# A change to a kernel

A Trainium2 kernel in Tile for eight cores. Each change is traced through the code before it is run; then its result is given, and at the end why.

## The inputs

From the reference program:

~~~python
kernel_name = 'mk_seq_postln_d1_jaxref_r4_1df04d'
~~~

The reference program's inputs, by name, type and shape, before any split over the cores:

~~~text
L0_attn_hidden: bfloat16 [8, 2048, 256]
L0_attn_Wk: bfloat16 [256, 256]
L0_attn_Wv: bfloat16 [256, 256]
L0_attn_Wr: bfloat16 [256, 256]
L0_attn_Wo: bfloat16 [256, 256]
L0_attn_time_decay: bfloat16 [256]
L0_attn_time_first: bfloat16 [256]
L0_attn_time_mix_key: bfloat16 [256]
L0_attn_time_mix_value: bfloat16 [256]
L0_attn_time_mix_receptance: bfloat16 [256]
L0_ffn_ln1_g: bfloat16 [256]
L0_ffn_ln1_b: bfloat16 [256]
L0_ffn_w1: bfloat16 [1024, 256]
L0_ffn_b1: bfloat16 [1024]
L0_ffn_ln2_g: bfloat16 [1024]
L0_ffn_ln2_b: bfloat16 [1024]
L0_ffn_w2: bfloat16 [256, 1024]
L0_ffn_b2: bfloat16 [256]
~~~

## The kernel

This version passes the check below.

~~~python
from concourse import mybir
from concourse.masks import make_identity
F32 = mybir.dt.float32
BF = mybir.dt.bfloat16
AF = mybir.ActivationFunctionType
OP = mybir.AluOpType
AX = mybir.AxisListType
ENG = mybir.EngineType
P = 128
T = 2048
D = 256
HF = 1024
C = 512
NCH = T // C
JT = C // P
EPS = 1e-5
NEG = -1e38
def input_shard_spec():
    return {"L0_attn_hidden": (("core_a", "core_b", "hbm"), None, None)}
def kernel(tc, ins, outs):
    nc = tc.nc
    out = outs[0]
    x = ins["L0_attn_hidden"]
    V, S, G, PE = nc.vector, nc.scalar, nc.gpsimd, nc.tensor
    from contextlib import ExitStack
    with ExitStack() as es:
        cst = es.enter_context(tc.sbuf_pool(name="cst", bufs=1))
        wk = es.enter_context(tc.sbuf_pool(name="wk", bufs=2))
        pp = es.enter_context(tc.psum_pool(name="pp", bufs=2))
        def ps(tag):
            return pp.tile([P, 512], F32, name=tag, tag=tag)
        every = [nc.dram_tensor(f"ev{c}", [8, P, JT * D], BF) for c in range(NCH)]
        cc = es.enter_context(
            tc.collective(replica_groups=[list(range(8))], shared_outs=[e[:, :, :] for e in every], sems=NCH)
        )
        es.enter_context(tc.manual_schedule(engines={ENG.Activation}))
        def row(n, k):
            return ins["L0_" + n][:].rearrange("(k p) -> k p", p=P)
        xt = [cst.tile([P, JT, D], BF, name=f"xt{c}") for c in range(NCH)]
        def ldx(c):
            nc.sync.dma_start(out=xt[c][:], in_=x[0, c * C:(c + 1) * C, :].rearrange("(j p) d -> p j d", p=P))
        idb = cst.tile([P, P], BF, name="idb")
        make_identity(nc, idb[:])
        wr_, wk_, wv_, wo_ = (cst.tile([P, 2, D], BF, name=n) for n in ("wr", "wk", "wv", "wo"))
        def ldw(eng, t, n):
            eng.dma_start(out=t[:], in_=ins["L0_attn_" + n][:, :].rearrange("(k p) d -> p k d", p=P))
        vra = cst.tile([10, P], BF, name="vra")
        vrb = cst.tile([28, P], BF, name="vrb")
        off = {}
        r0 = 0
        for n, k in (("attn_time_mix_receptance", 2), ("attn_time_mix_key", 2), ("attn_time_mix_value", 2),
                     ("attn_time_decay", 2), ("attn_time_first", 2)):
            off[n] = r0
            r0 += k
        def ldv(eng, n):
            eng.dma_start(out=vra[off[n]:off[n] + 2, :], in_=row(n, 2))
        w1n = cst.tile([P, 8, D], BF, name="w1n")
        w2n = cst.tile([P, 2, HF], BF, name="w2n")
        b2b = cst.tile([P, D], BF, name="b2b")
        ldx(0)
        ldw(nc.scalar, wk_, "Wk")
        ldv(nc.scalar, "attn_time_mix_key")
        ldv(nc.sync, "attn_time_mix_value")
        ldv(nc.sync, "attn_time_mix_receptance")
        ldv(nc.scalar, "attn_time_decay")
        ldv(nc.scalar, "attn_time_first")
        ldw(nc.scalar, wv_, "Wv")
        nc.sync.dma_start(out=w1n[:], in_=ins["L0_ffn_w1"][:, :].rearrange("(a p) d -> p a d", p=P))
        ldw(nc.sync, wr_, "Wr")
        nc.sync.dma_start(out=w2n[:], in_=ins["L0_ffn_w2"][:, :].rearrange("(a p) f -> p a f", p=P))
        ldx(1)
        r0 = 0
        for n, k in (("ffn_ln1_g", 2), ("ffn_ln1_b", 2), ("ffn_b1", 8), ("ffn_ln2_g", 8), ("ffn_ln2_b", 8)):
            nc.gpsimd.dma_start(out=vrb[r0:r0 + k, :], in_=row(n, k))
            off[n] = 10 + r0
            r0 += k
        ldx(2)
        ldx(3)
        ldw(nc.sync, wo_, "Wo")
        nc.sync.dma_start(out=b2b[:], in_=ins["L0_ffn_b2"][:].rearrange("(o d) -> o d", o=1).broadcast_to([P, D]))
        idf = cst.tile([P, P], F32, name="idf")
        V.tensor_copy(idf[:], idb[:])
        nib = cst.tile([P, P], BF, name="nib")
        V.tensor_scalar(nib[:], idb[:], -1.0, None, op0=OP.mult)
        mhalf = cst.tile([P, JT], F32, name="mhalf")
        V.memset(mhalf[:], -0.5)
        onesf = cst.tile([P, P], F32, name="onesf")
        V.memset(onesf[:], 1.0 / (HF * D))
        onesb = cst.tile([P, P], BF, name="onesb")
        V.memset(onesb[:], 1.0 / HF)
        xT = cst.tile([P, 2, T + 1], BF, name="xT")
        V.memset(xT[:, :, 0:1], 0.0)
        mx = [cst.tile([P, T + 1], BF, name=f"mx{i}") for i in range(2)]
        den = [cst.tile([P, T + 1], BF, name=f"den{i}") for i in range(2)]
        num = [cst.tile([P, T + 1], BF, name=f"num{i}") for i in range(2)]
        for i in range(2):
            V.memset(den[i][:, 0:1], 0.0)
            V.memset(num[i][:, 0:1], 0.0)
        def tload(c, dve=False):
            p = pp.tile([P, 2, C], BF, name="ptr", tag="misc")
            for k in range(2):
                for j in range(JT):
                    PE.transpose(p[:, k, j * P:(j + 1) * P], xt[c][:, j, k * P:(k + 1) * P], idb[:])
            dst = xT[:, :, 1 + c * C:1 + (c + 1) * C]
            if dve:
                V.tensor_copy(dst, p[:])
            else:
                S.copy(dst, p[:])
        tload(0, dve=True)
        vec = cst.tile([P, 38], F32, name="vec")
        vecb = cst.tile([P, 38], BF, name="vecb")
        pva = pp.tile([P, 10], BF, name="pva", tag="misc")
        PE.transpose(pva[:], vra[:], idb[:10, :10])
        V.tensor_copy(vec[:, 0:10], pva[:])
        def vcol(n, i):
            return vec[:, off[n] + i:off[n] + i + 1]
        omt = cst.tile([P, 6], F32, name="omt")
        V.tensor_scalar(omt[:], vec[:, 0:6], -1.0, 1.0, op0=OP.mult, op1=OP.add)
        mtf = cst.tile([P, 2], F32, name="mtf")
        V.tensor_scalar(mtf[:], vec[:, 8:10], 0.0, None, op0=OP.min)
        td = cst.tile([P, 2], F32, name="td")
        S.activation(td[:], vec[:, 6:8], AF.Exp)
        V.tensor_scalar(td[:], td[:], -1.0, None, op0=OP.mult)
        mixw = {}
        for n, q, t in (("k", 1, wk_), ("v", 2, wv_), ("r", 0, wr_)):
            a = cst.tile([P, 2, D], BF, name=f"wa_{n}")
            b = cst.tile([P, 2, D], BF, name=f"wb_{n}")
            for k in range(2):
                V.tensor_scalar(a[:, k, :], t[:, k, :], vec[:, 2 * q + k:2 * q + k + 1], None, op0=OP.mult)
                V.tensor_scalar(b[:, k, :], t[:, k, :], omt[:, 2 * q + k:2 * q + k + 1], None, op0=OP.mult)
            mixw[n] = (a, b)
        def proj(n, c, ct, tag):
            p = ps(tag)
            a, b = mixw[n]
            i = 0
            for w, o in ((a, 1), (b, 0)):
                for k in range(2):
                    PE.matmul(p[:], w[:, k, ct * P:(ct + 1) * P], xT[:, k, o + c * C:o + (c + 1) * C],
                              start=(i == 0), stop=(i == 3))
                    i += 1
            return p
        rg = [cst.tile([P, 2, C], BF, name=f"rg{c}") for c in range(NCH)]
        def gate(c):
            for ct in range(2):
                p = proj("r", c, ct, "misc")
                th = wk.tile([P, C], BF, name="th")
                S.activation(th[:], p[:], AF.Tanh, scale=0.5)
                G.tensor_scalar(rg[c][:, ct, :], th[:], 0.5, 0.5, op0=OP.mult, op1=OP.add)
        def front(c, ct):
            o = c * C
            prev, cur = mx[ct][:, o:o + C], mx[ct][:, 1 + o:1 + o + C]
            k_ps = proj("k", c, ct, "k")
            V.tensor_tensor_scan(cur, td[:, ct:ct + 1].to_broadcast([P, C]), k_ps[:],
                                 mx[ct][:, o:o + 1] if c else NEG, op0=OP.add, op1=OP.max)
            if c == 0:
                V.tensor_scalar(mx[ct][:, 0:1], mx[ct][:, 1:2], mtf[:, ct:ct + 1], None, op0=OP.add)
            PE.matmul(k_ps[:], nib[:], prev, start=False, stop=True, skip_group_check=True)
            a = wk.tile([P, C], BF, name="a", bufs=4)
            V.tensor_tensor(a[:], prev, cur, op=OP.subtract)
            qa = wk.tile([P, C], BF, name="qa", bufs=4)
            V.tensor_scalar(qa[:], k_ps[:], vcol("attn_time_first", ct), 40.0, op0=OP.add, op1=OP.min)
            PE.matmul(k_ps[:], idb[:], a[:], start=False, stop=True, skip_group_check=True)
            return dict(k=k_ps, a=a, qa=qa)
        vs = [cst.tile([P, 2, C], BF, name=f"v{c}") for c in range(NCH)]
        def vload(c):
            for ct in range(2):
                v_ps = proj("v", c, ct, "misc")
                S.copy(vs[c][:, ct, :], v_ps[:])
        def expss(c):
            sc = st[c]
            for ct in range(2):
                q = wk.tile([P, C], BF, name="q")
                S.activation(q[:], sc[ct]["qa"][:], AF.Exp)
                sc[ct]["q"] = q
            for ct in range(2):
                e1 = wk.tile([P, C], F32, name="e1")
                S.activation(e1[:], sc[ct]["a"][:], AF.Exp, bias=td[:, ct:ct + 1])
                sc[ct]["e1"] = e1
            for ct in range(2):
                e2 = wk.tile([P, C], BF, name="e2")
                S.activation(e2[:], sc[ct]["k"][:], AF.Exp)
                sc[ct]["e2"] = e2
            o = c * C
            for ct in range(2):
                e1, e2, q, v = sc[ct]["e1"], sc[ct]["e2"], sc[ct]["q"], vs[c][:, ct, :]
                ev = wk.tile([P, C], BF, name="ev")
                G.tensor_tensor(ev[:], e2[:], v, op=OP.mult)
                V.tensor_tensor_scan(den[ct][:, 1 + o:1 + o + C], e1[:], e2[:], den[ct][:, o:o + 1],
                                     op0=OP.mult, op1=OP.add)
                dq = wk.tile([P, C], BF, name="dq")
                G.tensor_tensor(dq[:], den[ct][:, o:o + C], q[:], op=OP.add)
                V.tensor_tensor_scan(num[ct][:, 1 + o:1 + o + C], e1[:], ev[:], num[ct][:, o:o + 1],
                                     op0=OP.mult, op1=OP.add)
                qv = wk.tile([P, C], BF, name="qv")
                G.tensor_tensor(qv[:], q[:], v, op=OP.mult)
                sc[ct].update(dq=dq, qv=qv)
        def mid(c, ct, st):
            o = c * C
            ld = wk.tile([P, C], F32, name="ld")
            S.activation(ld[:], st["dq"][:], AF.Ln)
            rc = wk.tile([P, C], BF, name="rc")
            S.activation(rc[:], ld[:], AF.Exp, scale=-1.0)
            nq = wk.tile([P, C], BF, name="nq")
            V.tensor_tensor(nq[:], st["qv"][:], num[ct][:, o:o + C], op=OP.add)
            rr0 = wk.tile([P, C], BF, name="rr0")
            V.tensor_tensor(rr0[:], nq[:], rg[c][:, ct, :], op=OP.mult)
            rr = wk.tile([P, C], BF, name="rr", bufs=4)
            V.tensor_tensor(rr[:], rr0[:], rc[:], op=OP.mult)
            st["rr"] = rr
        def rsqrt(y, x, n):
            I32 = mybir.dt.int32
            t = wk.tile([P, 8], F32, name="nt")
            V.tensor_scalar(t[:, 0:n].bitcast(I32), x.bitcast(I32), 1, None, op0=OP.logical_shift_right)
            V.tensor_scalar(y.bitcast(I32), t[:, 0:n].bitcast(I32), -1, 0x5F375A00, op0=OP.mult, op1=OP.add)
            for _ in range(3):
                V.tensor_tensor(t[:, 0:n], y, y, op=OP.mult)
                V.scalar_tensor_tensor(t[:, 0:n], t[:, 0:n], -0.5, x, op0=OP.mult, op1=OP.mult)
                V.scalar_tensor_tensor(y, t[:, 0:n], 1.5, y, op0=OP.add, op1=OP.mult)
        C0 = EPS * EPS / (1.0 + EPS)
        def wo_a(c, sts):
            p0s = []
            mv = wk.tile([P, JT, 2], F32, name="mv")
            for h in range(2):
                p0 = ps("misc")
                for jj in range(2):
                    j = 2 * h + jj
                    sl = p0[:, jj * D:(jj + 1) * D]
                    t0 = 1 + c * C + j * P
                    for k in range(2):
                        PE.matmul(sl[:, k * P:(k + 1) * P], xT[:, k, t0:t0 + P], idb[:], start=(k == 0),
                                  stop=False, skip_group_check=True)
                    for k in range(2):
                        PE.matmul(sl, sts[k]["rr"][:, j * P:(j + 1) * P], wo_[:, k, :], start=False, stop=(k == 1),
                                  skip_group_check=True)
                    bs = wk.tile([P, 6], F32, name="bs")
                    V.bn_stats(bs[:], sl)
                    V.bn_aggr(mv[:, j, :], bs[:])
                p0s.append(p0)
            va = wk.tile([P, 2, JT], F32, name="va")
            V.tensor_scalar(va[:, 0, :], mv[:, :, 1], C0, None, op0=OP.add)
            V.tensor_scalar(va[:, 1, :], mv[:, :, 1], EPS, None, op0=OP.add)
            rr_ = wk.tile([P, 2, JT], F32, name="rr_")
            rsqrt(rr_[:].rearrange("p a b -> p (a b)"), va[:].rearrange("p a b -> p (a b)"), 2 * JT)
            a1, r1 = rr_[:, 0, :], rr_[:, 1, :]
            nb = wk.tile([P, JT], F32, name="nb")
            V.scalar_tensor_tensor(nb[:], mv[:, :, 0], -1.0, a1, op0=OP.mult, op1=OP.mult)
            ra = wk.tile([P, JT], F32, name="ra")
            V.tensor_tensor(ra[:], va[:, 0, :], a1, op=OP.mult)
            V.tensor_tensor(ra[:], ra[:], r1, op=OP.mult)
            return p0s, a1, nb, ra
        def wo_b(c, p0s, a1, nb, ra):
            hn = cst.tile([P, JT, D], BF, name="hn", tag="hn", bufs=2)
            xc = cst.tile([P, JT, D], BF, name="xc", tag="xc", bufs=2)
            hT = cst.tile([P, 2, C], BF, name="hT", tag="hT", bufs=2)
            for j in range(JT):
                S.activation(hn[:, j, :], p0s[j // 2][:, (j % 2) * D:(j % 2 + 1) * D], AF.Identity,
                             bias=nb[:, j:j + 1], scale=a1[:, j:j + 1])
            ph = pp.tile([P, 2, C], BF, name="ph", tag="misc")
            for j in range(JT):
                for k in range(2):
                    PE.transpose(ph[:, k, j * P:(j + 1) * P], hn[:, j, k * P:(k + 1) * P], idb[:])
                G.tensor_scalar(xc[:, j, :], hn[:, j, :], ra[:, j:j + 1], 0.0, op0=OP.mult, op1=OP.add)
                G.tensor_tensor(xc[:, j, :], xc[:, j, :], cd[:], op=OP.add)
            S.copy(hT[:], ph[:])
            return hT, xc
        def ffn1(c, hT):
            g = cst.tile([P, 8, C], BF, name="g", tag="g", bufs=2)
            for f in range(8):
                p = ps("f1")
                for k in range(2):
                    PE.matmul(p[:], w1T[:, k, f * P:(f + 1) * P], hT[:, k, :], start=(k == 0), stop=(k == 1))
                S.activation(g[:, f, :], p[:], AF.Gelu, bias=b1p[:, f:f + 1])
            return g
        def ffn2(c, g, xc):
            y = cst.tile([P, JT, D], BF, name="y", tag="y", bufs=2)
            mv = wk.tile([P, JT, 2], F32, name="mv2")
            for j in range(JT):
                p = ps("f2")
                for f in range(8):
                    gs = g[:, f, j * P:(j + 1) * P]
                    PE.matmul(p[:, 0:D + 2], gs, w2c[:, f, :], start=(f == 0), stop=(f == 7), skip_group_check=True)
                    PE.matmul(p[:, 384:512], gs, gs, start=False, stop=(f == 7), skip_group_check=True)
                dg = wk.tile([P, P], F32, name="dg")
                ss = wk.tile([P, 3], F32, name="ss")
                V.scalar_tensor_tensor(dg[:], p[:, 384:512], HF * EPS, idf[:], op0=OP.add, op1=OP.mult,
                                       accum_out=ss[:, 0:1])
                V.scalar_tensor_tensor(ss[:, 1:2], p[:, D:D + 1], p[:, D + 1:D + 2], ss[:, 0:1], op0=OP.mult, op1=OP.add)
                V.tensor_scalar(ss[:, 2:3], ss[:, 1:2], 0.1 * HF * EPS, None, op0=OP.max)
                c1 = wk.tile([P, 1], F32, name="c1")
                G.tensor_tensor(c1[:], ss[:, 2:3], mhalf[:, 0:1], op=OP.pow)
                V.scalar_tensor_tensor(y[:, j, :], p[:, 0:D], c1[:], xc[:, j, :], op0=OP.mult, op1=OP.add)
                bs = wk.tile([P, 6], F32, name="bs2")
                V.bn_stats(bs[:], y[:, j, :])
                V.bn_aggr(mv[:, j, :], bs[:])
            rs = wk.tile([P, JT], F32, name="rs2")
            va = wk.tile([P, JT], F32, name="va2")
            V.tensor_scalar(va[:], mv[:, :, 1], EPS, None, op0=OP.add)
            G.tensor_tensor(rs[:], va[:], mhalf[:], op=OP.pow)
            nb = wk.tile([P, JT], F32, name="nb2")
            V.scalar_tensor_tensor(nb[:], mv[:, :, 0], -1.0, rs[:], op0=OP.mult, op1=OP.mult)
            ob = cst.tile([P, JT * D], BF, name="ob", tag="ob", bufs=2)
            for j in range(JT):
                G.tensor_scalar(ob[:, j * D:(j + 1) * D], y[:, j, :], rs[:, j:j + 1], nb[:, j:j + 1],
                                op0=OP.mult, op1=OP.add)
            inc = cc.remote_dma_broadcast_einops(every[c][:, :, :], ob[:], remote_sem=cc.sems[c], repeat="R p f -> S R p f")
            return inc
        def store(c, inc):
            cc.wait_inc(cc.sems[c], inc, acquire=[every[c][:, :, :]])
            for r in range(8):
                nc.sync.dma_start(out=out[r, c * C:(c + 1) * C, :].rearrange("(j p) d -> p j d", p=P),
                                  in_=every[c][r, :, :].rearrange("p (j d) -> p j d", j=JT))
        st = {}
        def fronts(c):
            st[c] = [front(c, ct) for ct in range(2)]
        def mids(c):
            for ct in range(2):
                mid(c, ct, st[c][ct])
        S.preload_act_table_set("exp_and_others")
        fronts(0)
        vload(0)
        gate(0)
        am = cst.tile([P, 2], F32, name="am")
        junk = wk.tile([P, 2048], BF, name="junk", tag="ta", bufs=1)
        S.activation(junk[:], w1n[:].rearrange("p a d -> p (a d)"), AF.Abs, accum_out=am[:, 0:1])
        S.activation(junk[:], w2n[:].rearrange("p a d -> p (a d)"), AF.Abs, accum_out=am[:, 1:2])
        expss(0)
        tload(1)
        fronts(1)
        vload(1)
        gate(1)
        S.preload_act_table_set("natural_log_exp_and_others")
        mids(0)
        expss(1)
        wo = {0: wo_a(0, st[0])}
        pvb = pp.tile([P, 28], BF, name="pvb", tag="f2")
        PE.transpose(pvb[:], vrb[:], idb[:28, :28])
        V.tensor_copy(vec[:, 10:38], pvb[:])
        V.tensor_copy(vecb[:, 10:38], pvb[:])
        pm = pp.tile([P, 2], F32, name="pm", tag="f2")
        PE.matmul(pm[:], onesf[:], am[:], start=True, stop=True)
        mean = cst.tile([P, 2], F32, name="mean")
        V.tensor_scalar(mean[:], pm[:], 1e-5, None, op0=OP.max)
        isc = cst.tile([P, 2], F32, name="isc")
        V.reciprocal(isc[:], mean[:])
        cmp_ = []
        for i, w in enumerate((w1n, w2n)):
            wf = w[:].rearrange("p a d -> p (a d)")
            a = cst.tile([P, 2048], BF, name="cpa", tag=f"cpa{i}")
            V.tensor_scalar(a[:], wf, isc[:, i:i + 1], 0.5, op0=OP.mult, op1=OP.is_gt)
            b = cst.tile([P, 2048], BF, name="cpb", tag=f"cpb{i}")
            V.tensor_scalar(b[:], wf, isc[:, i:i + 1], -0.5, op0=OP.mult, op1=OP.is_lt)
            cmp_.append((a, b))
        def tern_t(i, dst, src):
            a, b = cmp_[i]
            PE.matmul(dst, a[:, src:src + P], idb[:], start=False, stop=False, skip_group_check=True)
            PE.matmul(dst, b[:, src:src + P], nib[:], start=False, stop=True, skip_group_check=True)
        w1r = cst.tile([P, 2, HF], BF, name="w1r")
        w2r = cst.tile([P, 8, D], BF, name="w2r")
        zb = cst.tile([P, 512], BF, name="zb")
        V.memset(zb[:], 0.0)
        def evac(dst, p, i):
            if i % 2:
                V.tensor_copy(dst, p)
            else:
                S.copy(dst, p)
        for k in range(2):
            for h in range(2):
                p = ps("f2")
                PE.matmul(p[:], idb[:], zb[:], start=True, stop=True, skip_group_check=True)
                for a in range(4):
                    tern_t(0, p[:, a * P:(a + 1) * P], (4 * h + a) * D + k * P)
                evac(w1r[:, k, h * 512:(h + 1) * 512], p[:], k + h)
        for h in range(4):
            p = ps("f2")
            PE.matmul(p[:], idb[:], zb[:], start=True, stop=True, skip_group_check=True)
            for a in range(2):
                for k in range(2):
                    tern_t(1, p[:, a * D + k * P:a * D + (k + 1) * P], k * HF + (2 * h + a) * P)
            evac(w2r[:, 2 * h:2 * h + 2, :].rearrange("p a d -> p (a d)"), p[:], h)
        w1T = cst.tile([P, 2, HF], BF, name="w1T")
        gs1 = cst.tile([P, 2], F32, name="gs1")
        V.tensor_scalar(gs1[:], vec[:, off["ffn_ln1_g"]:off["ffn_ln1_g"] + 2], mean[:, 0:1], (1.0 + EPS) ** -0.5,
                        op0=OP.mult, op1=OP.mult)
        for k in range(2):
            V.tensor_scalar(w1T[:, k, :], w1r[:, k, :], gs1[:, k:k + 1], None, op0=OP.mult)
        pb = pp.tile([P, 8], F32, name="pb", tag="f2")
        ob1 = off["ffn_ln1_b"]
        for f in range(8):
            for k in range(2):
                PE.matmul(pb[:, f:f + 1], w1r[:, k, f * P:(f + 1) * P], vecb[:, ob1 + k:ob1 + k + 1],
                          start=(k == 0), stop=(k == 1))
        b1p = cst.tile([P, 8], F32, name="b1p")
        V.scalar_tensor_tensor(b1p[:], pb[:], mean[:, 0:1], vec[:, off["ffn_b1"]:off["ffn_b1"] + 8],
                               op0=OP.mult, op1=OP.add)
        g32 = cst.tile([P, 8], F32, name="g32")
        V.tensor_scalar(g32[:], vec[:, off["ffn_ln2_g"]:off["ffn_ln2_g"] + 8], mean[:, 1:2], float(HF) ** 0.5,
                        op0=OP.mult, op1=OP.mult)
        w2g = cst.tile([P, 8, D], BF, name="w2g")
        for f in range(8):
            G.tensor_scalar(w2g[:, f, :], w2r[:, f, :], g32[:, f:f + 1], 0.0, op0=OP.mult, op1=OP.add)
        pc = pp.tile([P, 2, D], F32, name="pc", tag="f2")
        lb0 = off["ffn_ln2_b"]
        for f in range(8):
            PE.matmul(pc[:, 1, :], vecb[:, lb0 + f:lb0 + f + 1].to_broadcast([P, P]), w2r[:, f, :],
                      start=(f == 0), stop=(f == 7), skip_group_check=True)
        for f in range(8):
            PE.matmul(pc[:, 0, :], onesb[:], w2g[:, f, :], start=(f == 0), stop=(f == 7), skip_group_check=True)
        cd = cst.tile([P, D], BF, name="cd")
        V.scalar_tensor_tensor(cd[:], pc[:, 1, :], mean[:, 1:2], b2b[:], op0=OP.mult, op1=OP.add)
        cb = cst.tile([P, D], F32, name="cb")
        V.tensor_copy(cb[:], pc[:, 0, :])
        w2c = cst.tile([P, 8, D + 2], BF, name="w2c")
        V.memset(w2c[:, :, D:D + 1], float(HF) ** -0.5)
        V.memset(w2c[:, :, D + 1:D + 2], -float(HF) ** -0.5)
        for f in range(8):
            G.tensor_tensor(w2c[:, f, 0:D], w2g[:, f, :], cb[:], op=OP.subtract)
        hx, g, incs = {}, {}, []
        hx[0] = wo_b(0, *wo[0])
        tload(2)
        vload(2)
        fronts(2)
        mids(1)
        expss(2)
        wo[1] = wo_a(1, st[1])
        S.preload_act_table_set("gelu_and_others")
        g[0] = ffn1(0, hx[0][0])
        hx[1] = wo_b(1, *wo[1])
        gate(2)
        tload(3)
        fronts(3)
        vload(3)
        gate(3)
        incs.append(ffn2(0, g[0], hx[0][1]))
        g[1] = ffn1(1, hx[1][0])
        S.preload_act_table_set("natural_log_exp_and_others")
        mids(2)
        expss(3)
        wo[2] = wo_a(2, st[2])
        incs.append(ffn2(1, g[1], hx[1][1]))
        S.preload_act_table_set("gelu_and_others")
        hx[2] = wo_b(2, *wo[2])
        g[2] = ffn1(2, hx[2][0])
        S.preload_act_table_set("natural_log_exp_and_others")
        mids(3)
        wo[3] = wo_a(3, st[3])
        incs.append(ffn2(2, g[2], hx[2][1]))
        S.preload_act_table_set("gelu_and_others")
        hx[3] = wo_b(3, *wo[3])
        g[3] = ffn1(3, hx[3][0])
        incs.append(ffn2(3, g[3], hx[3][1]))
        for c in range(NCH):
            store(c, incs[c])
~~~

## The check

Each version is built for the chip and then run in the instruction-level simulator with its race detector on. The run must end, and the outputs must be finite and agree with the reference within bounds. A version can fail by a data race, a semaphore race, a deadlock, NaN or inf, wrong values, a read of memory that it has not written, or a refusal by the build. The simulator fills memory that was never written with NaN and refuses most reads of bytes that still belong to an earlier tile. Tile gives a tile its slot at its first write; tiles of one tag take their slots in the order in which the code first writes them, while other ready work may be reordered; a deadlock over slots is found when the kernel is built. The race detector takes semaphore waits and drains, with what follows from them, as order. Queue order serves between TensorE's matmuls and transposes, except in the row-tile case below; on another engine it does not order a compute instruction's write after an earlier compute instruction's read, whatever the distance. It also counts as data races, when nothing orders them, two engines on one PSUM bank and 32-partition quadrant, reads included; two matmuls from different row tiles of one tiling mode into one bank and quadrant; and two Pool instructions in which different Q7 cores both read or both write the same 16 partitions, the cores being counted from each operand's start partition. A wait on an engine's compute instruction covers its earlier compute instructions. Most reads of SBUF or PSUM bytes last written under another tensor's name are refused, padding included.

## Change 1, to the kernel above

~~~diff
--- before.py
+++ after.py
@@ -221,7 +221,7 @@
             p0s = []
             mv = wk.tile([P, JT, 2], F32, name="mv")
             for h in range(2):
-                p0 = ps("misc")
+                p0 = ps("f2" if c < 2 else "misc")
                 for jj in range(2):
                     j = 2 * h + jj
                     sl = p0[:, jj * D:(jj + 1) * D]
@@ -255,7 +255,7 @@
             for j in range(JT):
                 S.activation(hn[:, j, :], p0s[j // 2][:, (j % 2) * D:(j % 2 + 1) * D], AF.Identity,
                              bias=nb[:, j:j + 1], scale=a1[:, j:j + 1])
-            ph = pp.tile([P, 2, C], BF, name="ph", tag="misc")
+            ph = pp.tile([P, 2, C], BF, name="ph", tag="f2" if c < 2 else "misc")
             for j in range(JT):
                 for k in range(2):
                     PE.transpose(ph[:, k, j * P:(j + 1) * P], hn[:, j, k * P:(k + 1) * P], idb[:])
@@ -309,29 +309,36 @@
             for r in range(8):
                 nc.sync.dma_start(out=out[r, c * C:(c + 1) * C, :].rearrange("(j p) d -> p j d", p=P),
                                   in_=every[c][r, :, :].rearrange("p (j d) -> p j d", j=JT))
+        S.preload_act_table_set("exp_and_others")
+        am = cst.tile([P, 2], F32, name="am")
+        junk = wk.tile([P, 2048], BF, name="junk", tag="ta", bufs=1)
+        S.activation(junk[:], w1n[:].rearrange("p a d -> p (a d)"), AF.Abs, accum_out=am[:, 0:1])
+        S.activation(junk[:], w2n[:].rearrange("p a d -> p (a d)"), AF.Abs, accum_out=am[:, 1:2])
+        wraw = [cst.tile([P, 2048], BF, name=f"wraw{i}") for i in range(2)]
+        def raw_t():
+            for k in range(2):
+                p = pp.tile([P, HF], BF, name="pw", tag="f1")
+                for a in range(8):
+                    PE.transpose(p[:, a * P:(a + 1) * P], w1n[:, a, k * P:(k + 1) * P], idb[:])
+                S.copy(wraw[0][:, k * HF:(k + 1) * HF], p[:])
+            for h in range(2):
+                p = pp.tile([P, 4, D], BF, name="pw2", tag="f2")
+                for a in range(4):
+                    f = 4 * h + a
+                    for k in range(2):
+                        PE.transpose(p[:, a, k * P:(k + 1) * P], w2n[:, k, f * P:(f + 1) * P], idb[:])
+                S.copy(wraw[1][:, h * HF:(h + 1) * HF], p[:].rearrange("p a d -> p (a d)"))
         st = {}
         def fronts(c):
             st[c] = [front(c, ct) for ct in range(2)]
         def mids(c):
             for ct in range(2):
                 mid(c, ct, st[c][ct])
-        S.preload_act_table_set("exp_and_others")
         fronts(0)
+        raw_t()
         vload(0)
         gate(0)
-        am = cst.tile([P, 2], F32, name="am")
-        junk = wk.tile([P, 2048], BF, name="junk", tag="ta", bufs=1)
-        S.activation(junk[:], w1n[:].rearrange("p a d -> p (a d)"), AF.Abs, accum_out=am[:, 0:1])
-        S.activation(junk[:], w2n[:].rearrange("p a d -> p (a d)"), AF.Abs, accum_out=am[:, 1:2])
         expss(0)
-        tload(1)
-        fronts(1)
-        vload(1)
-        gate(1)
-        S.preload_act_table_set("natural_log_exp_and_others")
-        mids(0)
-        expss(1)
-        wo = {0: wo_a(0, st[0])}
         pvb = pp.tile([P, 28], BF, name="pvb", tag="f2")
         PE.transpose(pvb[:], vrb[:], idb[:28, :28])
         V.tensor_copy(vec[:, 10:38], pvb[:])
@@ -342,45 +349,24 @@
         V.tensor_scalar(mean[:], pm[:], 1e-5, None, op0=OP.max)
         isc = cst.tile([P, 2], F32, name="isc")
         V.reciprocal(isc[:], mean[:])
-        cmp_ = []
-        for i, w in enumerate((w1n, w2n)):
-            wf = w[:].rearrange("p a d -> p (a d)")
-            a = cst.tile([P, 2048], BF, name="cpa", tag=f"cpa{i}")
-            V.tensor_scalar(a[:], wf, isc[:, i:i + 1], 0.5, op0=OP.mult, op1=OP.is_gt)
-            b = cst.tile([P, 2048], BF, name="cpb", tag=f"cpb{i}")
-            V.tensor_scalar(b[:], wf, isc[:, i:i + 1], -0.5, op0=OP.mult, op1=OP.is_lt)
-            cmp_.append((a, b))
-        def tern_t(i, dst, src):
-            a, b = cmp_[i]
-            PE.matmul(dst, a[:, src:src + P], idb[:], start=False, stop=False, skip_group_check=True)
-            PE.matmul(dst, b[:, src:src + P], nib[:], start=False, stop=True, skip_group_check=True)
-        w1r = cst.tile([P, 2, HF], BF, name="w1r")
-        w2r = cst.tile([P, 8, D], BF, name="w2r")
-        zb = cst.tile([P, 512], BF, name="zb")
-        V.memset(zb[:], 0.0)
-        def evac(dst, p, i):
-            if i % 2:
-                V.tensor_copy(dst, p)
-            else:
-                S.copy(dst, p)
-        for k in range(2):
-            for h in range(2):
-                p = ps("f2")
-                PE.matmul(p[:], idb[:], zb[:], start=True, stop=True, skip_group_check=True)
-                for a in range(4):
-                    tern_t(0, p[:, a * P:(a + 1) * P], (4 * h + a) * D + k * P)
-                evac(w1r[:, k, h * 512:(h + 1) * 512], p[:], k + h)
-        for h in range(4):
-            p = ps("f2")
-            PE.matmul(p[:], idb[:], zb[:], start=True, stop=True, skip_group_check=True)
-            for a in range(2):
-                for k in range(2):
-                    tern_t(1, p[:, a * D + k * P:a * D + (k + 1) * P], k * HF + (2 * h + a) * P)
-            evac(w2r[:, 2 * h:2 * h + 2, :].rearrange("p a d -> p (a d)"), p[:], h)
-        w1T = cst.tile([P, 2, HF], BF, name="w1T")
         gs1 = cst.tile([P, 2], F32, name="gs1")
         V.tensor_scalar(gs1[:], vec[:, off["ffn_ln1_g"]:off["ffn_ln1_g"] + 2], mean[:, 0:1], (1.0 + EPS) ** -0.5,
                         op0=OP.mult, op1=OP.mult)
+        g32 = cst.tile([P, 8], F32, name="g32")
+        V.tensor_scalar(g32[:], vec[:, off["ffn_ln2_g"]:off["ffn_ln2_g"] + 8], mean[:, 1:2], float(HF) ** 0.5,
+                        op0=OP.mult, op1=OP.mult)
+        tern = []
+        for i in (1, 0):
+            a = cst.tile([P, 2048], BF, name="cpa", tag=f"cpa{i}")
+            V.tensor_scalar(a[:], wraw[i][:], isc[:, i:i + 1], 0.5, op0=OP.mult, op1=OP.is_gt)
+            b = cst.tile([P, 2048], BF, name="cpb", tag=f"cpb{i}")
+            V.tensor_scalar(b[:], wraw[i][:], isc[:, i:i + 1], -0.5, op0=OP.mult, op1=OP.is_lt)
+            t = cst.tile([P, 2048], BF, name=f"tern{i}")
+            (G if i else V).tensor_tensor(t[:], a[:], b[:], op=OP.subtract)
+            tern.insert(0, t)
+        w1r = tern[0][:].rearrange("p (k f) -> p k f", k=2)
+        w2r = tern[1][:].rearrange("p (f d) -> p f d", f=8)
+        w1T = cst.tile([P, 2, HF], BF, name="w1T")
         for k in range(2):
             V.tensor_scalar(w1T[:, k, :], w1r[:, k, :], gs1[:, k:k + 1], None, op0=OP.mult)
         pb = pp.tile([P, 8], F32, name="pb", tag="f2")
@@ -392,9 +378,6 @@
         b1p = cst.tile([P, 8], F32, name="b1p")
         V.scalar_tensor_tensor(b1p[:], pb[:], mean[:, 0:1], vec[:, off["ffn_b1"]:off["ffn_b1"] + 8],
                                op0=OP.mult, op1=OP.add)
-        g32 = cst.tile([P, 8], F32, name="g32")
-        V.tensor_scalar(g32[:], vec[:, off["ffn_ln2_g"]:off["ffn_ln2_g"] + 8], mean[:, 1:2], float(HF) ** 0.5,
-                        op0=OP.mult, op1=OP.mult)
         w2g = cst.tile([P, 8, D], BF, name="w2g")
         for f in range(8):
             G.tensor_scalar(w2g[:, f, :], w2r[:, f, :], g32[:, f:f + 1], 0.0, op0=OP.mult, op1=OP.add)
@@ -407,45 +390,53 @@
             PE.matmul(pc[:, 0, :], onesb[:], w2g[:, f, :], start=(f == 0), stop=(f == 7), skip_group_check=True)
         cd = cst.tile([P, D], BF, name="cd")
         V.scalar_tensor_tensor(cd[:], pc[:, 1, :], mean[:, 1:2], b2b[:], op0=OP.mult, op1=OP.add)
-        cb = cst.tile([P, D], F32, name="cb")
-        V.tensor_copy(cb[:], pc[:, 0, :])
+        cb = cst.tile([P, 1, D], BF, name="cb")
+        V.tensor_copy(cb[:, 0, :], pc[:, 0, :])
         w2c = cst.tile([P, 8, D + 2], BF, name="w2c")
         V.memset(w2c[:, :, D:D + 1], float(HF) ** -0.5)
         V.memset(w2c[:, :, D + 1:D + 2], -float(HF) ** -0.5)
-        for f in range(8):
-            G.tensor_tensor(w2c[:, f, 0:D], w2g[:, f, :], cb[:], op=OP.subtract)
-        hx, g, incs = {}, {}, []
-        hx[0] = wo_b(0, *wo[0])
+        V.tensor_tensor(w2c[:, :, 0:D], w2g[:], cb[:].to_broadcast([P, 8, D]), op=OP.subtract)
+        hx, g, incs, wo = {}, {}, [], {}
+        def wos(c):
+            with tc.high_priority():
+                wo[c] = wo_a(c, st[c])
+        tload(1)
+        fronts(1)
+        vload(1)
+        gate(1)
+        expss(1)
+        S.preload_act_table_set("natural_log_exp_and_others")
+        mids(0)
+        wos(0)
         tload(2)
         vload(2)
         fronts(2)
         mids(1)
+        hx[0] = wo_b(0, *wo[0])
         expss(2)
-        wo[1] = wo_a(1, st[1])
+        wos(1)
         S.preload_act_table_set("gelu_and_others")
         g[0] = ffn1(0, hx[0][0])
         hx[1] = wo_b(1, *wo[1])
+        tload(3)
+        vload(3)
         gate(2)
-        tload(3)
+        gate(3)
         fronts(3)
-        vload(3)
-        gate(3)
         incs.append(ffn2(0, g[0], hx[0][1]))
         g[1] = ffn1(1, hx[1][0])
         S.preload_act_table_set("natural_log_exp_and_others")
         mids(2)
         expss(3)
-        wo[2] = wo_a(2, st[2])
+        wos(2)
+        hx[2] = wo_b(2, *wo[2])
+        mids(3)
+        wos(3)
+        S.preload_act_table_set("gelu_and_others")
         incs.append(ffn2(1, g[1], hx[1][1]))
-        S.preload_act_table_set("gelu_and_others")
-        hx[2] = wo_b(2, *wo[2])
         g[2] = ffn1(2, hx[2][0])
-        S.preload_act_table_set("natural_log_exp_and_others")
-        mids(3)
-        wo[3] = wo_a(3, st[3])
+        hx[3] = wo_b(3, *wo[3])
         incs.append(ffn2(2, g[2], hx[2][1]))
-        S.preload_act_table_set("gelu_and_others")
-        hx[3] = wo_b(3, *wo[3])
         g[3] = ffn1(3, hx[3][0])
         incs.append(ffn2(3, g[3], hx[3][1]))
         for c in range(NCH):
~~~

### Trace

1. Hunks in order.
 (a) `wo_a`: `p0` moves from tag "misc" to "f2" for c < 2.
 (b) `wo_b`: `ph` does the same.
 (c) The two `AF.Abs` passes move ahead of `fronts(0)`, and the exp table preload moves up in front of them. New tiles `wraw[0..1]` and `raw_t()`, with PSUM tiles `pw` (tag f1) and `pw2` (tag f2).
 (d) `raw_t()` is called after `fronts(0)`. The chunk 1 calls leave this place, so weight preparation follows `expss(0)`.
 (e) The `cmp_`/`tern_t`/`zb`/`evac` path is removed. `a - b` is formed on Vector or Pool into `tern0`, `tern1`, viewed as `w1r`, `w2r`. `g32` moves up.
 (f) `cb` becomes bf16 [P,1,D], and one Vector subtract fills `w2c`.
 (g) The main sequence is reordered. `wos` wraps `wo_a` in `tc.high_priority()`, and `expss(1)` precedes `mids(0)`.

2. PSUM budget. Tags are misc, k, f1 and f2, two slots each. `pw` is 1024 bf16 = 2048 bytes, and `pw2` is 4*256*2 = 2048 bytes. Each is one bank, so the total stays at eight.

3. Are the `raw_t` indices right?
 - For k=0, a=0 the transpose of `w1n[:, 0, 0:128]` puts w1[r, p] at column r. For k=1, a=7 it lands at `wraw[0]` column 1024+896+r, holding w1[896+r, 128+p]. The view `(k f)` gives `w1r[:, 1, 896+r]`, the value the old path produced from `(4h+a)*D + k*P`.
 - For w2, h=1, a=3, k=1: f=7, source `w2n[:, 1, 896:1024]`, destination h*1024+3*256+128 = 1920, which equals f*D + k*P. The view `(f d)` reads it as `w2r[:, 7, 128:256]`.
 - Both `wraw` tiles are filled, k=0,1 and h=0,1 covering 2048 columns each.

4. Transposes into PSUM. The Trainium skill's PSUM page says a 2-byte transpose writes pairs as words and overwrites without accumulating. Each output here is 128 unit-step elements on a 256-byte boundary, so each element lands at its own address. A flag clear by the next transpose costs nothing, because nothing accumulates in these banks.

5. Ternary values. `a` is w*isc > 0.5 and `b` is w*isc < -0.5, so `a - b` is -1, 0 or 1, exact in bf16. The loop goes i=1, then i=0, with `tern.insert(0, t)`, ending as [t0, t1], so the two views take the right tiles. `isc[:, i:i+1]` matches `am` columns 0 (w1) and 1 (w2). The Pool subtract has SBUF operands only, all starting at partition 0, so each core keeps its own 16 partitions.

6. `w2c` and `cb`. `cb[:, 0, :]` is written from `pc[:, 0, :]`, then broadcast with step 0 over eight rows. Vector reads two SBUF inputs, both from partition 0. The output rows step 258 elements and columns 256, 257 come from the memsets. Does bf16 `cb` break the bounds? Its relative error is about 2^-9 of a column mean far smaller than one `w2g` entry, and the result was already rounded to bf16 in `w2c`. The shift stays well below that existing rounding in aggregate, so this is a small numerical risk.

7. Space. Growth is wraw 8192 + tern 8192 - w1r 4096 - w2r 4096 - zb 1024 - cb 512 = 6656 bytes. The visible sum, padded to 32 bytes, is:
 - cst through `vs` 79200;
 - `hn`, `xc`, `hT`, `g`, `y`, `ob` 36864, to 116064;
 - `am` and `wraw` 8224, to 124288;
 - four [P,2] constants 128 and compares 16384, to 140800;
 - tern 8192, `w1T` 4096, `b1p` 32, `w2g` 4096, `cd`+`cb` 1024, `w2c` 4128, to 162368.
 - wk: big tiles 38912, `dg` 1024, small ones 896, `junk` 4096, making 44928.

 The total is 207296, against about 208 KiB = 212992. It fits by about 5,500 bytes on what is printed.

8. Does `expss(1)` before `mids(0)` deadlock? `dq` and `qv` have two slots each, held by chunk 0 until `mids(0)` reads them. Activation runs in code order: q, e1, e2 of chunk 1, then Ln of `mids(0)`. The chunk 1 exps need slots of q, e1, e2, which are freed by the chunk 0 Pool and Vector work in `expss(0)`. None of them needs a chunk 1 `dq`. Ln then reads the chunk 0 `dq`, which frees the slot for the chunk 1 write on Pool. `mids(0)` needs from Pool only `rg[0]`, `dq(0)` and `qv(0)`, all earlier in the code. The chain has no cycle.

9. The same reorder and data. `mids(0)` reads `num[ct][:, 0:512]`. The chunk 1 scan writes columns 513 to 1024 and reads column 512, so the ranges are disjoint. The chunk 2 and 3 exps follow `mids(1)` and `mids(2)`, so their `dq` slots are free.

10. Slots of f2. The order is pw2, pw2, pvb, pm, pb, pc, p0(0)x2, ph(0), p0(1)x2, ph(1), then `ffn2(0)`. ph(0) needs the slot of the first p0, freed by `hn` j=0,1 and the statistics. p0(1) needs ph(0), freed by `S.copy(hT...)`, and the second p0(0), both on Activation before `expss(2)`. Its first matmul needs only `xT`, so high priority may take the slots early, but no f2 tile stands between p0(1) and its reader. For misc, p0(2)x2 come after `gate(3)`, then ph(2), then p0(3)x2, then ph(3). `mids(3)` and `fronts(3)` use no misc. No Activation instruction sits in `wo_a`, so the manual order is not crossed.

11. Does high priority disturb accumulation? In one `p0` bank, jj=1 begins with `start=True`, which clears the bits of the bank. Were it moved before the `rr` matmuls of jj=0, that sum would be overwritten. The statistics `V.bn_stats(bs[:], sl)` on jj=0 read the same bank before it, and Tile serializes two engines on one bank. That read depends on the jj=0 `rr` matmuls, so jj=1 stays behind.

12. The k tag: `fronts(1)` follows `expss(0)`, `fronts(2)` follows `expss(1)`, `fronts(3)` follows `expss(2)`, so the exps release each pair first.

13. Chunk buffers with depth 2. `wo_b(2)` reuses `xc(0)`, last read in `ffn2(0)`, earlier in the code. `wo_b(3)` follows `ffn2(1)`, which frees `xc(1)`. `ffn1(2)` follows `ffn2(0)` and `ffn1(3)` follows `ffn2(1)`. All close.

14. Tables and early reads. Identity and Copy are in every set by the skill's ScalarE page; Ln and Exp run after the natural_log preload. `gate(2)` and `gate(3)` stay under gelu as before. The early Abs waits on input DMAs that need nothing from Activation's later stream. `cd`, `w1T`, `b1p` and `w2c` are written before `wo_b(0)` and `ffn1(0)` in the code.

15. Weighing. No certain fault was found. The riskiest new access is the chunk 1 `dq` write ahead of the chunk 0 read; the Activation order, chunk 1 exps then Ln of `dq(0)`, closes it. Remaining doubt lies in the SBUF margin and the bf16 `cb`. The forecast is that the version will pass.

Verdict before the run: it passes the check (chance of passing: 82 in 100).

### Result

The version passed the check.

## Why change 1 passed

A near version deadlocked:

~~~text
concourse.bass_interp.DeadlockException: Deadlock detected!
Tile ptr_591 (needed by I-592, InstMatmult from kernel.py::103) is waiting for a slot of tag 'misc' of pool 'pp' (bufs=2); all of that tag's slots are held by misc_540, misc_555.
If the tiles on a line above must be live at the same time, raise bufs= for their tag or give some of them another tag.
Core 0, ins I-593, InstMatmult from kernel.py::103 deadlocked waiting for instruction I-592, InstMatmult from kernel.py::103 to start in instruction I-593
Core 0, ins I-594, InstMatmult from kernel.py::103 deadlocked waiting for instruction I-592, InstMatmult from kernel.py::103 to start in instruction I-594
[cut]
~~~

From that version to this one:

~~~diff
--- before.py
+++ after.py
@@ -222,5 +222,5 @@
             mv = wk.tile([P, JT, 2], F32, name="mv")
             for h in range(2):
-                p0 = ps("misc")
+                p0 = ps("f2" if c < 2 else "misc")
                 for jj in range(2):
                     j = 2 * h + jj
@@ -256,5 +256,5 @@
                 S.activation(hn[:, j, :], p0s[j // 2][:, (j % 2) * D:(j % 2 + 1) * D], AF.Identity,
                              bias=nb[:, j:j + 1], scale=a1[:, j:j + 1])
-            ph = pp.tile([P, 2, C], BF, name="ph", tag="misc")
+            ph = pp.tile([P, 2, C], BF, name="ph", tag="f2" if c < 2 else "misc")
             for j in range(JT):
                 for k in range(2):
~~~

The easiest place to break was the life of `wo_a`'s two PSUM tiles. `wos(0)` fills both `p0` tiles, and their last reader is the `hn` activation in `wo_b(0)`. The new order puts `tload(2)` and `vload(2)` between them, and both take "misc" tiles from a tag with two slots.

`manual_schedule(engines={ENG.Activation})` keeps Activation in code order, so `S.copy(dst, p[:])` of `tload(2)` stands ahead of `hn`. With `p0` on "misc" that copy needs `ptr`, `ptr` needs a slot, and the slot is freed only by the later `hn`.

The near version's message says this: `ptr_591` waits for "misc", whose slots "are held by misc_540, misc_555". Only `tload` makes a tile called `ptr`; the holders are the two `p0` of `wos(0)`. One counter numbers tiles and instructions (`ptr_591`, then `I-592`), and counting through `wo_a` puts its two `p0` 15 apart and its last instruction at 590.

`p0 = ps("f2" if c < 2 else "misc")` keeps it right: no f2 tile lies between either early `p0` pair and its `wo_b`. For c of 2 and 3 no other misc tile lies between.

The earlier passing kernel, with misc throughout, was protected by order: `hx[0] = wo_b(0, *wo[0])` stood before `tload(2)`. The rule comes from the message and the code. The deadlock was found at build, so nothing reached a chip.

The trace in hindsight. The forecast was right. Step 10 decided it: it follows the f2 slots to `hn` and finds no f2 tile in between. It never says what misc would have done, and step 15 ranks `dq` as riskiest instead of these slots.

Step 7 is false in "four [P,2] constants 128": there are three (`mean`, `isc`, `gs1`) plus `g32`, which is [P, 8]. The 128 bytes and the total 207296 recount correctly.

Step 8 closes only `dq`. The chunk 1 `qv` slot is freed by `nq` on Vector. With Vector and Pool both in code order, that `nq` stands behind the chunk 1 `num` scan for ct=1, whose `ev` stands behind that `qv` on Pool; only Activation is held to code order, so Vector or Pool may reorder. Step 6's size of the column mean was a guess. Step 14 is loose in saying that Exp runs after the natural_log preload: `expss(0)` and `expss(1)` stand before it, under the exp set, which also holds Exp. The pass settles the space, bf16 `cb` and slot doubts.

To carry over. When calls are reordered on an engine held to code order, list for each PSUM tag the tiles first written between a tile's fill and its last reader. If their evacuation stands ahead of that reader on the engine and the tag has no slot left, the build deadlocks.
